# Graph attention over 3125 nodes and 53125 edges sorted by destination

A Trainium2 kernel in raw Bass, and a series of changes to it. Each change is traced through the code, then its result is given.

The kernel sorts the edges by destination node, runs one attention layer over the sorted edges and then two further attention layers, with sums gathered in PSUM. The sort counts edges in a table `H` of 32 high digits by 128 low digits: one-hot operands go through 104 groups of accumulating matmuls, and the prefix sums of `H` are copied to `Hs` beside two extra columns that hold each row's tile count and first tile. A second loop over the same groups uses `KEYS` and `LOOK` matmuls to give each edge its rank and its row's values, from which `rows_vector` computes the target row for the scatter that `scatter0_gpsimd` issues. Every engine has its own program, and named semaphores such as `s_oh`, `s_ohu`, `s_look` and `s_first` order the engines and free the double buffers. Many tiles share bytes of `arena` and `work`, so several waits exist only to keep a later tile from overwriting one still being read.

## The inputs

The reference program's inputs, by name, type and shape:

~~~text
x: float32 [3125, 64]
src: int32 [53125]
dst: int32 [53125]
edge_attr_8: float32 [53125, 8]
L0_gnn_Wq: float32 [64, 64]
L0_gnn_bq: float32 [64]
L0_gnn_Wk: float32 [64, 64]
L0_gnn_bk: float32 [64]
L0_gnn_Wv: float32 [64, 64]
L0_gnn_bv: float32 [64]
L0_gnn_Wo: float32 [64, 64]
L0_gnn_bo: float32 [64]
L1_gnn_W_P_w: float32 [64, 128]
L1_gnn_W_P_b: float32 [128]
L1_gnn_W_pos: float32 [1, 128]
L1_gnn_qT: float32 [2, 128, 128]
L1_gnn_kT: float32 [2, 128, 128]
L1_gnn_vT: float32 [2, 128, 128]
L1_gnn_ln_scale: float32 [2, 128]
L1_gnn_ln_bias: float32 [2, 128]
L1_gnn_inv_w: float32 [128, 64]
L1_gnn_inv_b: float32 [64]
~~~

## The kernel

This version passes the check below. Parts that the changes do not touch are left out, as marked.

~~~python
import itertools
from contextlib import ExitStack
import concourse.bass as bass
from concourse import mybir
P = 128
N = 3125
E = 53125
D0, H0 = 64, 8
DM, H1 = 128, 4
LAYERS = 2
NB = -(-N // P)
NPAD = NB * P
TG = 4
SLOTS = 4
RING = 10
HI = 32
W0P = 2 + H0
VW0 = 96
PB = 512 // VW0
NP = -(-NB // PB)
BIG = 1.0e38
CB = 4
EC = -(-E // P)
TAIL = E - (EC - 1) * P
EG = 4
NEG = EC // EG
QUAD = 4
SIZES = [1, 3] + [QUAD] * 24 + [3, 1]
ENDS = list(itertools.accumulate(SIZES))
NQ = len(SIZES)
T = 440
NG = T // TG
BC = 8
FAR = -1000
CLAMPED = "the vector engine clamps the block numbers to the last block"
PC = EC // 4
STEPS = 3
CG = EC // EG
INV = 2
FREE = 68
HEAD = 8
AHEAD = 4
LATE = 10
LOW = 2048
C = -(-NB // CB)
OWN = [(c, range(c * CB, min(c * CB + CB, NB))) for c in range(C)]
FIRST = [OWN[C - 1]] + OWN[:C - 1]
assert (2 + AHEAD) * EG * P // 2 <= (NP - 1) * T
assert NB % CB == 1 and N % P and ENDS[-1] == NEG and NPAD - N < P
assert T * P + P > E + NB * (P - 1) and T % BC == 0 and BC % TG == 0
assert EC % 4 == 0 and PC % EG == 0 and T * (LOW - 1) < 1 << 24 and NPAD * P < LOW * LOW and T <= 512
def turned_groups(g):
    per, first = 4 * (2 * NB + 1) // STEPS // 4, 4 * NG // 4
    at = lambda n: min(CG, max(0, (n - per) * CG // (first - per - 3)))
    return range(at(g), at(g + 1))
assert turned_groups(NG - 4).stop == CG and 4 <= INV * EG // 2
assert all(m // (PC // EG) < (g + 1) * STEPS // (2 * NB + 1) for g in range(NG) for m in turned_groups(g))
def build(nc, x, src, dst, edge_attr, wq, bq, wk, bk, wv, bv, wo, bo, wp, wpb, wpos, qT, kT, vT,
          ln_scale, ln_bias, inv_w, inv_b, out):
    f32, i32, f16, bf16 = mybir.dt.float32, mybir.dt.int32, mybir.dt.float16, mybir.dt.bfloat16
    ALU = mybir.AluOpType
    ACT = mybir.ActivationFunctionType
    AX = mybir.AxisListType
    ds = bass.ds
    ctx = ExitStack()
    with ctx:
        def sb(name, shape, dt=f32):
            return ctx.enter_context(nc.sbuf_tensor(name, shape, dt))
        def dram(name, shape, dt=f32):
            return nc.dram_tensor(name, shape, dt, kind="Internal").ap()
        def sem(name):
            return ctx.enter_context(nc.semaphore(name))
        def sems(name, n):
            return [sem(f"{name}{k}") for k in range(n)]
# ... lines 75 to 105 left out
        def taker(tensor, taken):
            at = [taken]
            def take(*shape, dt=f32):
                size = 1
                for n in shape:
                    size *= n
                words = size if dt in (f32, i32) else -(-size // 2)
                ap = tensor[:, at[0]:at[0] + words]
                at[0] += words
                if dt is not f32:
                    ap = ap.bitcast(dt)[:, 0:size]
                if len(shape) == 2:
                    ap = ap.rearrange("p (a b) -> p a b", a=shape[0])
                if len(shape) == 3:
                    ap = ap.rearrange("p (a b c) -> p a b c", a=shape[0], b=shape[1])
                return ap
            return take
        take = taker(arena, 18944)
        src1, dst1 = take(EC, dt=i32), take(EC, dt=i32)
        digit_i = take(EC, dt=i32)
        khi, klo = take(EC, dt=f16), take(EC, dt=f16)
        keyc = take(EC)
        A16 = take(2, EG, HI, dt=f16)
        B16 = take(2, EG, P, dt=f16)
        AT = take(2, EG, P)[0:HI]
        diag = take(2 * EG, P, dt=f16)
        zeros16 = take(P, dt=f16)
        Hs = take(2, P + 2)[0:HI]
        more = take(2 * QUAD * EG * 2).rearrange("p (q c k) -> p q c k", q=2, k=2)
        scr, scr2 = take(2, 2, 2 * P), take(2, 2, P)
        rank, first = take(QUAD, EG), take(QUAD, EG)
        place, ratio, lane, over = (take(QUAD * EG) for _ in range(4))
        lane_i = take(QUAD * EG, dt=i32)
        cnt, incl, seed = take(P)[0:HI], take(P)[0:HI], take(P)[0:HI]
        look = take(4)[0:HI]
        per_lane = take(QUAD * EG)
        tiles_i = take(2, dt=i32)[0:HI, 0:1]
        tiles_f, ends0 = (take(1)[0:HI] for _ in range(2))
        ge0_all = take(T)
        ge0, klo_f = ge0_all[0:HI], ge0_all[:, 0:EC]
        step0_all = take(NP - 1, T)
        step0 = step0_all[32:33]
        near_low = step0_all.rearrange("p a b -> p (a b)")[:, 0:(2 + AHEAD) * EG * P // 2].bitcast(f16).rearrange(
            "p (b j e) -> p b j e", b=2 + AHEAD, j=EG)
        near16, low16 = near_low[:, 0:2, :, :], near_low[:, 2:2 + AHEAD, :, :]
        high16 = take(AHEAD, EG, HI, dt=f16)
        attr = work[:, P:P + EC * H0].rearrange("p (a b) -> p a b", a=EC)
        kvst = attr.rearrange("p a b -> p (a b)")[:, 0:NB * 2 * D0].rearrange("p (a b) -> p a b", a=NB)
# ... lines 154 to 180 left out
        RT = take(2, TG * P)
# ... lines 182 to 215 left out
        R = sb("R", [P, SLOTS, TG, P])
# ... lines 217 to 223 left out
        CH = NB * H0 // 2
# ... lines 225 to 230 left out
        PS = ctx.enter_context(nc.psum_tensor("PS", [P, 8 * 512], f32))
# ... lines 232 to 238 left out
        s_v = sem("s_v")
        s_key = sem("s_key")
        s_oh = sem("s_oh")
        s_ohu = sem("s_ohu")
        s_far = sem("s_far")
        s_low = sem("s_low")
        s_scan = sem("s_scan")
        s_tiles = sem("s_tiles")
        s_starts = sem("s_starts")
        s_seed = sem("s_seed")
        s_look0 = sem("s_look0")
        s_ge0 = sem("s_ge0")
        s_blk0 = sem("s_blk0")
# ... lines 252 to 304 left out
        s_carry = sem("s_carry")
        s_carries = sem("s_carries")
        s_shift = sem("s_shift")
        s_ex = sem("s_ex")
        s_clear0 = sem("s_clear0")
        s_R0 = sem("s_R0")
        s_vw0 = sem("s_vw0")
        s_wb = sem("s_wb")
        s_sum0 = sem("s_sum0")
        s_o = sem("s_o")
        s_rows = sem("s_rows")
        s_xb = sem("s_xb")
        s_out = sem("s_out")
# ... lines 318 to 352 left out
        def vstep(ins):
            vcount[0] += 1
            ins.then_inc(s_v, 1)
            nc.vector.wait_ge(s_v, vcount[0])
        def vlag(ins):
            vcount[0] += 1
            ins.then_inc(s_v, 1)
            nc.vector.wait_ge(s_v, vcount[0] - 1)
        def since(eng, semaphore, value):
            if value > 0:
                eng.wait_ge(semaphore, value)
        H = banks[0][0:HI, 0:P]
        KEYS = [banks[2 + n][:, 0:2 * P] for n in range(2)]
        LOOK = [banks[4 + n][:, 0:2 * (P + 2)].rearrange("p (j e) -> p j e", j=2) for n in range(2)]
        ATP = banks[6].bitcast(f16)[0:HI, 0:EG * P].rearrange("p (j e) -> p j e", j=EG)
        STARTS = banks[7][0:HI, 0:1]
        BLOCKS0 = banks[7][:, 0:T]
        SPAN = banks[7][0:1, 480:480 + HI]
        COUNTS, BEFORE = banks[7][:, 0:NB], banks[7][:, 32:32 + NB]
        BLOCKS1 = banks[7][:, 0:T]
        def loads_sync(sp):
            most = (EC - 1) * P
            sp.wait_ge(s_tail, 1)
            for to, at in ((src1, src), (dst1, dst)):
                sp.dma_start(to[:, 0:EC - 1], at[0:most].rearrange("(p t) -> p t", p=P)).then_inc(s_ends, 16)
                sp.dma_start(to[0:TAIL, EC - 1:EC], at[most:E].rearrange("(p t) -> p t", t=1)
                             ).then_inc(s_ends, 16)
# ... lines 380 to 393 left out
        iota_l = iota16[:, :].unsqueeze(1).to_broadcast([P, EG, P])
        def highs(to, g):
            cols = slice(g * EG, g * EG + EG)
            return nc.vector.tensor_tensor(to, iota_h, khi[:, cols].unsqueeze(2).to_broadcast([P, EG, HI]),
                                           ALU.is_equal)
        def lows(to, g):
            cols = slice(g * EG, g * EG + EG)
            return nc.vector.tensor_tensor(to, iota_l, klo[:, cols].unsqueeze(2).to_broadcast([P, EG, P]),
                                           ALU.is_equal)
        def onehots(g, b):
            highs(A16[:, b, :, :], g)
            lows(B16[:, b, :, :], g).then_inc(s_oh, 1)
        def keys_vector(dve):
            dve.wait_ge(s_ends, 64)
            vstep(nc.vector.tensor_scalar(digit_i, dst1, 7, None, ALU.logical_shift_right))
            vstep(nc.vector.tensor_copy(khi, digit_i))
            vstep(nc.vector.tensor_scalar(digit_i, dst1, P - 1, None, ALU.bitwise_and))
            vstep(nc.vector.tensor_copy(klo, digit_i))
            nc.vector.tensor_copy(klo_f, digit_i)
            nc.vector.tensor_scalar(keyc, dst1, -2048.0, None, ALU.add).then_inc(s_key, 1)
        def payload_gpsimd(gp):
            gp.wait_ge(s_ends, 64)
            gp.wait_ge(s_attr, 32)
            gp.wait_ge(s_fill, 16)
            nc.gpsimd.tensor_scalar(S0[:, 0:EC, 0:1], dst1.unsqueeze(2), 1.0, None, ALU.add)
            nc.gpsimd.tensor_copy(S0[:, 0:EC, 1:2].bitcast(i32), src1.unsqueeze(2)).then_inc(s_pay, 1)
            nc.gpsimd.tensor_copy(S0[:, 0:EC - 1, 2:W0P], attr[:, 0:EC - 1, :])
            nc.gpsimd.tensor_copy(S0[0:TAIL, EC - 1, 2:W0P], attr[0:TAIL, EC - 1, :]).then_inc(s_paya, 1)
        def sort_vector(dve):
            for g in range(NEG):
                since(dve, s_ohu, g - AHEAD + 1)
                done = highs(high16[:, g % AHEAD, :, :], g)
                if g % 3 < 2:
                    done = lows(low16[:, g % AHEAD, :, :], g)
                done.then_inc(s_oh, 1)
            dve.wait_ge(s_ohu, NEG)
            vstep(nc.vector.tensor_copy(cnt, H))
            vstep(nc.vector.tensor_tensor_scan(incl, ones[0:HI, :], cnt, 0.0, ALU.mult, ALU.add))
            nc.vector.tensor_tensor(seed, incl, cnt, ALU.subtract).then_inc(s_seed, 1)
            vstep(nc.vector.tensor_scalar(tiles_i, incl[:, P - 1:P], float(P - 1), None, ALU.add))
            vstep(nc.vector.tensor_scalar(tiles_i, tiles_i, 7, None, ALU.logical_shift_right))
            nc.vector.tensor_copy(tiles_f, tiles_i).then_inc(s_tiles, 1)
            onehots(0, 0)
            dve.wait_ge(s_tiles, 1)
            for n in range(2):
                nc.vector.tensor_scalar(Hs[:, n, P:P + 1], tiles_f, 1.0, None, ALU.max)
            dve.wait_ge(s_starts, 1)
            for n in range(2):
                nc.vector.tensor_copy(Hs[:, n, P + 1:P + 2], STARTS)
            nc.vector.tensor_copy(look[:, 1:2], STARTS).then_inc(s_look0, 1)
            for g in range(NEG):
                if g == LATE:
                    dve.wait_ge(s_look0, 1)
                    vstep(nc.vector.tensor_tensor(ends0, look[:, 1:2], tiles_f, ALU.add))
                    nc.vector.tensor_scalar(ge0, iota_t[0:HI, :], ends0, None, ALU.is_ge).then_inc(s_ge0, 1)
                if g == LATE + 2:
                    tables0_vector(dve)
                q = next(n for n, end in enumerate(ENDS) if g < end)
                b, s = g % 2, g - ENDS[q] + SIZES[q]
                if g + 1 < NEG:
                    dve.wait_ge(s_h, g * (EG // 2) + 1)
                    since(dve, s_first, g * (EG // 2))
                    onehots(g + 1, 1 - b)
                for j in range(EG):
                    c = g * EG + j
                    u, k = c // 2, c % 2
                    if k == 0:
                        since(dve, s_first, u - 1)
                        dve.wait_ge(s_bc, u + 1)
                    nc.vector.scalar_tensor_tensor(
                        scr[:, u % 2, k, 0:(k + 1) * P], KEYS[u % 2][:, 0:(k + 1) * P], keyc[:, c:c + 1],
                        ones_below[:, (1 - k) * P:2 * P], ALU.is_equal, ALU.mult,
                        accum_out=rank[:, s, j:j + 1])
                    if k == 0:
                        dve.wait_ge(s_look, u + 1)
                    nc.vector.scalar_tensor_tensor(
                        scr2[:, u % 2, k, :], LOOK[u % 2][:, k, 0:P], 1.0, B16[:, b, j, :], ALU.mult, ALU.mult,
                        accum_out=first[:, s, j:j + 1])
                    if k == 1:
                        nc.vector.tensor_copy(more[:, q % 2, s * EG + j - 1:s * EG + j + 1, :],
                                              LOOK[u % 2][:, :, P:P + 2]).then_inc(s_first, 1)
                if g + 1 == ENDS[q]:
                    rows_vector(dve, q)
        def rows_vector(dve, q):
            n, last = SIZES[q] * EG, ENDS[q] * EG
            counts, starts = more[:, q % 2, 0:n, 0], more[:, q % 2, 0:n, 1]
            at, share, ln, ov, recip = place[:, 0:n], ratio[:, 0:n], lane[:, 0:n], over[:, 0:n], per_lane[:, 0:n]
            dve.wait_ge(s_first, last // 2)
            vstep(nc.vector.tensor_tensor(at, rank.rearrange("p a b -> p (a b)")[:, 0:n],
                                          first.rearrange("p a b -> p (a b)")[:, 0:n], ALU.add))
            vstep(nc.vector.reciprocal(recip, counts))
            vstep(nc.vector.scalar_tensor_tensor(share, at, 0.5, recip, ALU.add, ALU.mult))
            vstep(nc.vector.tensor_copy(lane_i[:, 0:n], share))
            vstep(nc.vector.tensor_copy(ln, lane_i[:, 0:n]))
            vstep(nc.vector.tensor_tensor(ov, ln, share, ALU.is_gt))
            vstep(nc.vector.tensor_tensor(ln, ln, ov, ALU.subtract))
            vstep(nc.vector.scalar_tensor_tensor(ov, ln, 1.0, counts, ALU.mult, ALU.mult))
            vstep(nc.vector.scalar_tensor_tensor(ln, ln, float(T), ov, ALU.mult, ALU.subtract))
            vstep(nc.vector.tensor_tensor(ln, ln, starts, ALU.add))
            nc.vector.tensor_tensor(rows0[:, last - n:last], ln, at, ALU.add).then_inc(s_row, 1)
            dve.wait_ge(s_row, q + 1)
        def tables0_vector(dve):
            dve.wait_ge(s_blk0, 1)
            vstep(nc.vector.tensor_scalar(blk_bc, BLOCKS0, float(NB - 1), None, ALU.min))
            nc.vector.tensor_copy(blk0, blk_bc[0:1, :])
            for k in range(NP - 1):
                done = nc.vector.tensor_scalar(step0[:, k, :], blk_bc[32:33, :], float(PB * (k + 1)), float(512 - PB * VW0),
                                               ALU.is_ge, ALU.mult)
            vstep(done)
            for k in range(1, NP - 1):
                vstep(nc.vector.tensor_tensor(step0[:, 0, :], step0[:, 0, :], step0[:, k, :], ALU.add))
            vstep(nc.vector.scalar_tensor_tensor(off0, blk_bc[32:33, :], float(VW0), step0[:, 0, :], ALU.mult,
                                                 ALU.add))
            nc.vector.tensor_copy(span0[:, :], SPAN).then_inc(s_span, 1)
            vstep(nc.vector.tensor_scalar(blk_bc, blk_bc, float(P), 1.0, ALU.mult, ALU.add))
        def sort_tensor(pe):
            nc.tensor.matmul(H, zeros16[:, 0:HI], zeros16, start=True, stop=True, skip_group_check=True)
            def count(high, low):
                return nc.tensor.matmul(H, high, low, start=False, stop=True, skip_group_check=True)
            for g in range(NEG):
                pe.wait_ge(s_oh, g + 1)
                k = g // 3
                if g % 3 == 2:
                    pe.wait_ge(s_low, k + 1)
                for j in range(EG):
                    done = count(high16[:, g % AHEAD, j, :],
                                 near16[:, k % 2, j, :] if g % 3 == 2 else low16[:, g % AHEAD, j, :])
                done.then_inc(s_ohu, 1)
            pe.wait_ge(s_seed, 1)
            nc.tensor.matmul(H, ident[0:HI, 0:HI], seed, start=True, stop=True,
                             skip_group_check=True).then_inc(s_h, 1)
            pe.wait_ge(s_tiles, 1)
            nc.tensor.matmul(STARTS, above[0:HI, 0:HI], tiles_f, start=True, stop=True).then_inc(s_starts, 1)
            def transposes(g, b):
                pe.wait_ge(s_oh, NEG + g + 1)
                since(pe, s_ats, g)
                for j in range(EG):
                    done = nc.tensor.transpose(ATP[:, j, :], A16[:, b, j, :], ident16[:, :])
                done.then_inc(s_at, 1)
            pe.wait_ge(s_look0, 1)
            transposes(0, 0)
            for g in range(NEG):
                b = g % 2
                if g == LATE + 1:
                    nc.tensor.matmul(SPAN, look[:, 1:2], ident[0:HI, 0:HI], start=True, stop=True)
                    pe.wait_ge(s_ge0, 1)
                    nc.tensor.matmul(BLOCKS0, ones[0:HI, :], ge0, start=True, stop=True).then_inc(s_blk0, 1)
                pe.wait_ge(s_ats, g + 1)
                for k in range(EG // 2):
                    u = g * (EG // 2) + k
                    n = u % 2
# ... lines 545 to 549 left out
                    at = (2 * u) % (2 * EG)
                    nc.tensor.matmul(KEYS[n], ones16[:, :], diag[:, at:at + 2, :].rearrange("p a e -> p (a e)"),
                                     start=True, stop=True).then_inc(s_bc, 1)
                    for j in range(2):
                        done = nc.tensor.matmul(LOOK[n][:, j, :], AT[:, b, 2 * k + j, :], Hs[:, n, :],
                                                start=True, stop=True)
                    done.then_inc(s_look, 1)
                    if g + 1 < NEG and k == 0:
                        transposes(g + 1, 1 - b)
        def lows_scalar(act):
            act.wait_ge(s_key, 1)
            for k in range(NEG // 3):
                since(act, s_ohu, 3 * (k - 1))
                for j in range(EG):
                    c = (3 * k + 2) * EG + j
                    done = nc.scalar.activation(near16[:, k % 2, j, :], iota16[:, :], ACT.Abs, scale=-1.0,
                                                bias=klo_f[:, c:c + 1])
                done.then_inc(s_far, 1)
                act.wait_ge(s_far, k + 1)
                nc.scalar.activation(near16[:, k % 2, :, :], near16[:, k % 2, :, :], ACT.Relu, scale=-1.0,
                                     bias=ones[:, 0:1]).then_inc(s_low, 1)
        def sort_scalar(act):
            act.wait_ge(s_key, 1)
            def diagonals(u):
                for c in (2 * u, 2 * u + 1):
                    done = nc.scalar.activation(diag[:, c % (2 * EG), :], ident16[:, :], ACT.Copy,
                                                scale=keyc[:, c:c + 1])
                done.then_inc(s_diag, 1)
            def transposed(g, b):
                act.wait_ge(s_at, g + 1)
                nc.scalar.copy(AT[:, b, :, :], ATP).then_inc(s_ats, 1)
            def table(n, slot):
                act.wait_ge(s_h, n)
                nc.scalar.copy(Hs[:, slot, 0:P], H).then_inc(s_hs, 1)
            for u in range(EG // 2):
                diagonals(u)
            table(1, 0)
            transposed(0, 0)
            for g in range(NEG):
                for k in range(EG // 2):
                    u = g * (EG // 2) + k
                    if u + 1 < EC // 2:
                        since(act, s_look, u)
                        table(u + 2, (u + 1) % 2)
                    if g + 1 < NEG:
                        since(act, s_bc, u - 1)
                        diagonals(u + EG // 2)
                if g + 1 < NEG:
                    transposed(g + 1, 1 - g % 2)
        def scatter0_gpsimd(gp, q):
            gp.wait_ge(s_row, q + 1)
            for c in range((ENDS[q] - SIZES[q]) * EG, ENDS[q] * EG):
                n = P if c < EC - 1 else TAIL
                gp.indirect_dma_start(
                    out=sorted_d, out_offset=bass.IndirectOffsetOnAxis(ap=rows0[0:n, c:c + 1], axis=0),
                    in_=S0[0:n, c, :], in_offset=None).then_inc(s_sc0, 16)
        def scatters_gpsimd(gp):
            gp.wait_ge(s_fill, 16)
            gp.wait_ge(s_pay, 1)
            gp.wait_ge(s_paya, 1)
            for q in range(NQ):
                scatter0_gpsimd(gp, q)
        def group_vector(dve):
            dve.wait_ge(s_pay, 1)
            vstep(nc.vector.tensor_scalar(word_i, src1, 7, None, ALU.logical_shift_right))
            vstep(nc.vector.tensor_copy(blk_f, word_i))
            vstep(nc.vector.tensor_scalar(word_i, src1, P - 1, None, ALU.bitwise_and))
            vstep(nc.vector.scalar_tensor_tensor(place_f, dst1, float(P), word_i, ALU.mult, ALU.add))
            vstep(nc.vector.tensor_scalar(back1[:, :], src1, float(NPAD), None, ALU.is_lt))
            vstep(nc.vector.scalar_tensor_tensor(place1, place_f, 1.0, back1[:, :], ALU.add, ALU.mult))
            vstep(nc.vector.tensor_scalar(word_i, place1, LOW - 1, None, ALU.bitwise_and))
            vstep(nc.vector.tensor_copy(low1[:, :], word_i))
            vstep(nc.vector.tensor_scalar(word_i, place1, LOW.bit_length() - 1, None, ALU.logical_shift_right))
            vstep(nc.vector.tensor_copy(high1[:, :], word_i))
            nc.vector.memset(ones1, 1.0)
            for b in range(NB):
                done = nc.vector.tensor_scalar(A1[:, b, :], blk_f, float(b), None, ALU.is_equal, ALU.add,
                                               accum_out=tot1[:, b:b + 1])
            done.then_inc(s_tot1, 1)
            dve.wait_ge(s_cnt1, 1)
            vstep(nc.vector.tensor_scalar(cnt1_i, COUNTS, float(P - 1), None, ALU.add))
            vstep(nc.vector.tensor_scalar(cnt1_i, cnt1_i, 7, None, ALU.logical_shift_right))
            vstep(nc.vector.tensor_copy(cnt1, cnt1_i))
            vstep(nc.vector.tensor_tensor_scan(end1, ones[:, 0:NB], cnt1, 0.0, ALU.mult, ALU.add))
            vstep(nc.vector.tensor_tensor(base1, end1, cnt1, ALU.subtract))
            vstep(nc.vector.scalar_tensor_tensor(base1, base1, float(P), BEFORE, ALU.mult, ALU.add))
            vstep(nc.vector.tensor_scalar(base1, base1, -1.0, None, ALU.add))
            vstep(nc.vector.scalar_tensor_tensor(sel1, end1[0:NB, :], 1.0, ident[0:NB, 0:NB], ALU.mult,
                                                 ALU.mult, accum_out=endp1))
            nc.vector.tensor_scalar(ge1, iota_t[0:NB, :], endp1, None, ALU.is_ge).then_inc(s_ge1, 1)
            dve.wait_ge(s_blk1, 1)
            vstep(nc.vector.tensor_scalar(blk1, BLOCKS1[64:65, :], float(NB - 1), None, ALU.min))
# ... lines 642 to 681 left out
        STAIRS = [banks[2 + n][:, 0:T] for n in range(2)]
# ... lines 683 to 722 left out
        def gstep(ins):
            gcount[0] += 1
            ins.then_inc(s_g, 1)
            nc.gpsimd.wait_ge(s_g, gcount[0])
        def constants_gpsimd(gp):
            kw = dict(allow_small_or_imprecise_dtypes=True)
            nc.gpsimd.memset(src1[:, EC - 1:EC], NPAD)
            nc.gpsimd.memset(dst1[:, EC - 1:EC], NPAD).then_inc(s_tail, 1)
            nc.gpsimd.memset(xs[:, NB - 1:NB, :], 0.0).then_inc(s_zero, 1)
            nc.gpsimd.iota(diff, [[1, P]], base=0, channel_multiplier=-1, **kw)
            nc.gpsimd.iota(iota[:, :], [[1, P]], base=0, channel_multiplier=0, **kw)
            nc.gpsimd.iota(iota16[:, :], [[1, P]], base=0, channel_multiplier=0, **kw)
            nc.gpsimd.iota(iota_t, [[1, T]], base=0, channel_multiplier=0, **kw).then_inc(s_const, 1)
            nc.gpsimd.memset(eps[:, :], 1e-6).then_inc(s_zero, 1)
            gstep(nc.gpsimd.memset(S0[:, :, :], 0.0))
            nc.gpsimd.memset(S0[:, :, 0:1], float(FAR)).then_inc(s_pat, 1)
        def constants_vector(dve):
            nc.vector.memset(ones, 1.0)
            nc.vector.memset(ones16[:, :], 1.0)
            nc.vector.memset(zeros16, 0.0)
            dve.wait_ge(s_const, 1)
            nc.vector.tensor_scalar(ident[:, :], diff, 0.0, None, ALU.is_equal)
            nc.vector.tensor_scalar(ident16[:, :], diff, 0.0, None, ALU.is_equal)
            nc.vector.tensor_scalar(below[:, :], diff, 0.0, None, ALU.is_lt)
            nc.vector.tensor_scalar(after[:, :], diff, 1.0, None, ALU.is_equal)
            nc.vector.tensor_scalar(node[:, :], diff[:, 0:1], -1.0, None, ALU.mult)
            nc.vector.tensor_scalar(above[:, :], diff, 0.0, None, ALU.is_gt).then_inc(s_mask, 1)
            dve.wait_ge(s_mask, 1)
        def load_weights(sp):
            def w(dst_ap, src_ap):
                sp.dma_start(dst_ap, src_ap).then_inc(s_w, 16)
                wcount[0] += 16
# ... lines 755 to 774 left out
        def load_x(sp):
            sp.wait_ge(s_zero, 1)
            full = (NB - 1) * P
            sp.dma_start(xs[:, 0:NB - 1, :], x[0:full].rearrange("(b p) c -> p b c", p=P)).then_inc(s_x, 16)
            sp.dma_start(xs[0:N - full, NB - 1, :], x[full:N]).then_inc(s_x, 16)
        def norm_vector(dve, n, dev_h, dev_sq):
# ... lines 781 to 791 left out
            vstep(nc.vector.tensor_tensor(dev_h, dev_h,
                                          var[:, :].unsqueeze(2).to_broadcast([P, NB, D0]), ALU.mult))
            nc.vector.tensor_scalar(dev_h, dev_h, 0.0, None, ALU.max).then_inc(s_hn, 1)
        def norm_scalar(act, n):
            act.wait_ge(s_var, n + 1)
            nc.scalar.activation(var[:, :], var[:, :], ACT.Sqrt).then_inc(s_std, 1)
        def turned_scalar(act, n):
            for c, own in OWN:
                act.wait_ge(s_tp, n * C + c + 1)
                nc.scalar.copy(hT[0:D0, c * CB * P:(own[-1] + 1) * P],
                               banks[c][0:D0, 0:len(own) * P]).then_inc(s_ts, 1)
# ... lines 803 to 810 left out
        def project0_tensor(pe):
            pe.wait_ge(s_w, wcount[0])
            for b in range(NB):
                since(pe, s_pjs, b - 3)
                nc.tensor.matmul(banks[b % 4][:, 0:3 * D0], hT[0:D0 + 1, b * P:(b + 1) * P], W0[:, :], start=True,
                                 stop=True).then_inc(s_pj, 1)
        def project0_scalar(act):
            act.wait_ge(s_paya, 1)
            for b in range(NB):
                act.wait_ge(s_pj, b + 1)
                nc.scalar.copy(q0[:, b, :], banks[b % 4][:, 0:D0])
                nc.scalar.copy(kvst[:, b, :], banks[b % 4][:, D0:3 * D0]).then_inc(s_pjs, 1)
        def tables0_sync(sp):
            for c, own in OWN:
                sp.wait_ge(s_pjs, own[-1] + 1)
                sp.dma_start(kv0_d[own[0] * P:(own[-1] + 1) * P].rearrange("(b p) c -> p b c", p=P),
                             kvst[:, own[0]:own[-1] + 1, :]).then_inc(s_tab0, 16)
        def gather0_gpsimd(gp):
            gp.wait_ge(s_tab0, 16 * C)
            gp.wait_ge(s_head, 16)
            for g in range(NG):
                if g == HEAD:
                    gp.wait_ge(s_S, 16)
                since(gp, s_prod0, g - SLOTS + 1)
                since(gp, s_vc, g - SLOTS + 1)
                for j in range(TG):
                    t = g * TG + j
                    gp.indirect_dma_start(
                        out=kv_near[:, g % SLOTS, j, :], out_offset=None, in_=kv0_d,
                        in_offset=bass.IndirectOffsetOnAxis(ap=S0[:, t, 1:2].bitcast(i32), axis=0)
                    ).then_inc(s_kv0[g % SLOTS], 16)
        def seg0_vector(dve):
            dve.wait_ge(s_head, 16)
            dve.wait_ge(s_S, 16)
            nodes = S0[:, :, 0:1].rearrange("p t w -> p (t w)")
            nc.vector.tensor_tensor(seg0[:, :], nodes, blk_bc, ALU.subtract).then_inc(s_seg0, 1)
            dve.wait_ge(s_seg0, 1)
            vstep(nc.vector.tensor_tensor(gate0[:, 1:T], nodes[:, 1:T], nodes[:, 0:T - 1], ALU.is_equal))
# ... lines 849 to 860 left out
        def seg0_sync(sp):
            sp.wait_ge(s_t0s, 1)
            sp.dma_start(segT0_d.rearrange("(a p) e -> p a e", a=4), segT).then_inc(s_t0d, 16)
            sp.wait_ge(s_t0d, 16)
        def spread0_sync(sp):
            for u in range(T // BC):
                since(sp, s_RT0, (u - 3) * (BC // TG))
                sp.dma_start(segb[:, u % 4, :], segT0_d[u * BC:(u + 1) * BC, :].rearrange("t e -> (t e)")
                             .partition_broadcast(P)).then_inc(s_segb0[u % 4], 16)
        def a_vector(dve):
            def one_hot_t(g):
# ... lines 872 to 875 left out
                nc.vector.tensor_scalar(RT[:, g % 2, :], segb[:, u % 4, at:at + TG * P], node[:, 0:1], None,
                                        ALU.is_equal).then_inc(s_RT0, 1)
            one_hot_t(0)
            dve.wait_ge(s_span, 1)
# ... lines 880 to 905 left out
        def load_tensor(table, g, most):
            _, got = nc.values_load_multi_w_load_instructions(
                table[:, g * TG:(g + 1) * TG], min_val=0, max_val=most, engines=[mybir.EngineType.PE],
                skip_runtime_bounds_check_because=CLAMPED)
            return got
# ... lines 911 to 930 left out
        LGT = S0[:, :, 2:W0P].rearrange("p t h -> p h t")
        places0 = []
        def load_spans():
            _, got = nc.values_load_multi_w_load_instructions(
                span0[0:1, 0:NB + 1], min_val=0, max_val=T, engines=[mybir.EngineType.DVE])
            places0.extend(got)
        def runs(source_f, source_b):
            for h in range(H0):
                nc.vector.tensor_tensor_scan(fwd[:, h, 1:T + 1], gate0[:, 0:T], source_f[:, h, :], -BIG, ALU.min,
                                             ALU.max)
                done = nc.vector.tensor_tensor_scan(bwd[:, h, T:0:-1], gate0[:, T:0:-1], source_b[:, h, ::-1], -BIG,
                                                    ALU.min, ALU.max)
            vstep(done)
        def max_vector(dve):
            dve.wait_ge(s_vc, NG)
            dve.wait_ge(s_gate, 1)
            dve.wait_ge(s_lg0, NG)
            for n in range(2):
                nc.vector.memset(banks[n], 0.0)
            nodes = S0[:, :, 0:1].rearrange("p t w -> p w t")
            for line in (fwd, bwd):
                nc.vector.tensor_copy(line[:, H0:H0 + 1, 1:T + 1], nodes)
                nc.vector.memset(line[:, :, 0:1], -BIG)
                nc.vector.memset(line[:, :, T + 1:T + 2], -BIG)
            runs(LGT, LGT)
# ... lines 956 to 967 left out
            dve.wait_ge(s_lines, 2)
            nc.vector.memset(banks[4], 0.0).then_inc(s_clear0, 1)
            last_f, first_b, one, joined = (lines[:, k, :, :] for k in range(4))
            vstep(nc.vector.tensor_tensor(link, one, joined, ALU.min))
# ... lines 972 to 995 left out
            vstep(nc.vector.tensor_tensor(fwd[:, 0:H0, 1:T + 1], fwd[:, 0:H0, 1:T + 1],
                                          bwd[:, 0:H0, 1:T + 1], ALU.max))
            nc.vector.tensor_tensor(LGT, LGT, fwd[:, 0:H0, 1:T + 1], ALU.subtract).then_inc(s_shift, 1)
        def max_tensor(pe):
            pe.wait_ge(s_ends_l, 1)
# ... lines 1001 to 1018 left out
        def max_scalar(act):
# ... lines 1020 to 1025 left out
            at = S0[:, :, 2:W0P]
            nc.scalar.activation(at, at, ACT.Exp).then_inc(s_ex, 1)
            act.wait_ge(s_ex, 1)
        def b_vector(dve):
# ... lines 1030 to 1044 left out
        def b_scalar(act):
            for g in range(NG):
                since(act, s_sum0, g - 1)
                nc.scalar.copy(vw0[:, g % 2, :, D0:D0 + H0], S0[:, g * TG:(g + 1) * TG, 2:W0P]).then_inc(s_wb, 1)
        def b_tensor(pe):
            pe.wait_ge(s_clear0, 1)
            for g in range(NG):
                places = load_tensor(off0, g, NP * 512 - VW0)
# ... lines 1053 to 1059 left out
        PARTS = [(banks[n][:, 0:(min(n * PB + PB, NB) - n * PB) * VW0].rearrange("p (b c) -> p b c", c=VW0),
# ... lines 1061 to 1080 left out
        def ones_gpsimd(gp):
            gp.wait_ge(s_shift, 1)
            nc.gpsimd.memset(hT[D0:D0 + 2, :], 1.0).then_inc(s_rows, 1)
        def out_tensor(pe):
            pe.wait_ge(s_rows, 1)
# ... lines 1086 to 1095 left out
        def seg1_sync(sp):
            sp.wait_ge(s_t1s, 1)
            sp.dma_start(segT1_d.rearrange("(a p) e -> p a e", a=4), segT).then_inc(s_t1d, 16)
            sp.wait_ge(s_t1d, 16)
# ... lines 1100 to 1154 left out
        NUM = PS[:, 0:NB * DM].rearrange("p (b c) -> p b c", c=DM)
        rden1 = rden[:, :, :].rearrange("p b h -> p (b h)")[:, 0:NB * H1]
        rden1_h = rden1.rearrange("p (b h) -> p b h", h=H1)
        DEN = PS[:, NB * DM:NB * (DM + H1)]
# ... lines 1159 to 1163 left out
        def gather1_gpsimd(gp, l):
            if l == 0:
                gp.wait_ge(s_S1, 1)
            gp.wait_ge(s_tab1, 16 * C * (l + 1))
            for g in range(NG):
                n = l * NG + g
                s = n % RING
                since(gp, s_vw1, n - RING + 1)
                for j in range(TG):
                    t = g * TG + j
                    gp.indirect_dma_start(
                        out=ring[s][:, j, :], out_offset=None, in_=kv1_d[l],
                        in_offset=bass.IndirectOffsetOnAxis(ap=S1[:, t, 1:2], axis=0)).then_inc(s_kv1[s], 16)
        def c_vector(dve, l):
            def one_hot_t(g):
# ... lines 1179 to 1184 left out
                nc.vector.tensor_scalar(RT[:, g % 2, :], segb[:, (n // (BC // TG)) % 4, at:at + TG * P],
                                        node[:, 0:1], None, ALU.is_equal).then_inc(s_RT1, 1)
            def logits(g):
                n = l * NG + g
# ... lines 1189 to 1200 left out
                nc.vector.tensor_scalar(red[:, g % 2, 0:TG * H1], red[:, g % 2, 0:TG * H1], -10.0, 10.0,
                                        ALU.max, ALU.min).then_inc(s_clip1, 1)
            def weigh(g):
                n = l * NG + g
# ... lines 1205 to 1246 left out
        def c_tensor(pe, l):
            blocks = [None] * 3
            def load(g):
                _, blocks[g % 3] = nc.values_load_multi_w_load_instructions(
                    blk1[:, g * TG:(g + 1) * TG], min_val=0, max_val=NB - 1, engines=[mybir.EngineType.PE],
                    skip_runtime_bounds_check_because=CLAMPED)
# ... lines 1253 to 1261 left out
            def sums(g):
# ... lines 1263 to 1266 left out
                for j in range(TG):
                    nc.tensor.matmul(PS[:, ds(blocks[g % 3][j] * DM, DM)], R[:, s, j, :], vw[:, n % 3, j, :],
                                     start=False, stop=True, skip_group_check=True)
                    done = nc.tensor.matmul(PS[:, ds(blocks[g % 3][j] * H1 + NB * DM, H1)], R[:, s, j, :],
                                            wts[:, n % 3, j, :], start=False, stop=True, skip_group_check=True)
                done.then_inc(s_sum1, 1)
            pe.wait_ge(s_clear, l + 1)
            load(0)
# ... lines 1275 to 1281 left out
        def post_vector(dve, l):
# ... lines 1283 to 1306 left out
            def output(i, c, own):
                lo, hi = own[0], own[-1] + 1
                dve.wait_ge(s_fin, i + 1)
                nc.vector.tensor_tensor(xs[:, lo:hi, :], xs[:, lo:hi, :],
                                        banks[6 + i % 2][:, 0:(hi - lo) * D0].rearrange("p (b c) -> p b c", c=D0),
                                        ALU.add).then_inc(s_add, 1)
            dve.wait_ge(s_sum1, (l + 1) * NG)
            vstep(nc.vector.tensor_scalar(rden1, DEN, 1e-8, None, ALU.add))
            vstep(nc.vector.reciprocal(rden1, rden1))
# ... lines 1316 to 1389 left out
        def _(sp):
            loads_sync(sp)
            tables0_sync(sp)
            sorted_sync(sp)
            seg0_sync(sp)
            spread0_sync(sp)
            tables1_sync(sp, 0)
            seg1_sync(sp)
            spread1_sync(sp, 0, range(T // BC))
            spread1_sync(sp, 1, range(4))
            tables1_sync(sp, 1)
            spread1_sync(sp, 1, range(4, T // BC))
            for i, (c, own) in enumerate(FIRST):
                sp.wait_ge(s_add, i + 1)
                lo, hi = own[0] * P, min((own[-1] + 1) * P, N)
                if hi % P:
                    sp.dma_start(out[lo:hi], xs[0:hi - lo, own[0], :]).then_inc(s_out, 16)
                else:
                    sp.dma_start(out[lo:hi].rearrange("(b p) c -> p b c", p=P),
                                 xs[:, own[0]:own[-1] + 1, :]).then_inc(s_out, 16)
            sp.wait_ge(s_out, 16 * C)
        @block.gpsimd
        def _(gp):
            constants_gpsimd(gp)
            payload_gpsimd(gp)
            scatters_gpsimd(gp)
            gather0_gpsimd(gp)
            ones_gpsimd(gp)
            for l in range(LAYERS):
                gather1_gpsimd(gp, l)
        @block.vector
        def _(dve):
            constants_vector(dve)
            keys_vector(dve)
            sort_vector(dve)
            dve.wait_ge(s_x, 32)
            norm_vector(dve, 0, hs_early, sq_early)
            group_vector(dve)
            seg0_vector(dve)
            a_vector(dve)
            max_vector(dve)
            b_vector(dve)
            out0_vector(dve)
            norm_vector(dve, 1, hs, sq)
            dve.wait_ge(s_w, wcount[0])
            nc.vector.tensor_tensor(xs[:, :, :], xs[:, :, :], invb[:, :].unsqueeze(1).to_broadcast([P, NB, D0]),
                                    ALU.add).then_inc(s_xb, 1)
            embed_vector(dve)
            seg1_vector(dve)
            for l in range(LAYERS):
                clear_vector(dve, l)
                c_vector(dve, l)
                dve.wait_ge(s_xb, 1)
                post_vector(dve, l)
        @block.scalar
        def _(act):
            lows_scalar(act)
            sort_scalar(act)
            norm_scalar(act, 0)
            turned_scalar(act, 0)
            project0_scalar(act)
            a_scalar(act)
            max_scalar(act)
            b_scalar(act)
            turned_scalar(act, 1)
            norm_scalar(act, 1)
            turned_scalar(act, 2)
            embed_scalar(act)
            for l in range(LAYERS):
                c_scalar(act, l)
                post_scalar(act, l)
        @block.tensor
        def _(pe):
            pe.wait_ge(s_mask, 1)
            pe.wait_ge(s_zero, 2)
            sort_tensor(pe)
            turned_tensor(pe, 0, hs_early)
            project0_tensor(pe)
            pe.wait_ge(s_pjs, NB)
            group_tensor(pe)
            seg_tensor(pe, seg0, s_seg0, s_t0)
            a_tensor(pe)
            max_tensor(pe)
            b_tensor(pe)
            turned_tensor(pe, 1, hs)
            out_tensor(pe)
            turned_tensor(pe, 2, hs)
            embed_tensor(pe)
            pe.wait_ge(s_qkv, NB)
            seg_tensor(pe, seg1, s_seg1, s_t1)
            for l in range(LAYERS):
                c_tensor(pe, l)
                post_tensor(pe, l)
_INS = ['x', 'src', 'dst', 'edge_attr_8', 'L0_gnn_Wq', 'L0_gnn_bq', 'L0_gnn_Wk', 'L0_gnn_bk', 'L0_gnn_Wv',
# ... lines 1484 to 1486 left out
def kernel(**inputs):
# ... lines 1488 to 1493 left out
    for name in _INS:
        a = _np.ascontiguousarray(inputs[name])
        arrays[f"in_{name}_dram"] = a
        args.append(nc.dram_tensor(f"in_{name}_dram", a.shape, _mybir.dt.from_np(a.dtype), kind="ExternalInput").ap())
    args.append(nc.dram_tensor("out_0_dram", (N, D0), _mybir.dt.from_np(_np.dtype("float32")),
# ... lines 1499 to 1503 left out
~~~

## The check

Each version is built for the chip and then run in the instruction-level simulator with its race detector on. The run must end, and the outputs must be finite and agree with the reference within bounds. A version can fail by a data race (a PSUM bank conflict among them), a semaphore race, a deadlock, NaN or inf, wrong values, a read of memory that it has not written, or a refusal by the build. The simulator fills memory that was never written with NaN and refuses most reads of bytes that still belong to an earlier tile.

## Change 1, to the kernel above

~~~diff
--- before.py
+++ after.py
@@ -46,6 +46,7 @@
 OWN = [(c, range(c * CB, min(c * CB + CB, NB))) for c in range(C)]
 FIRST = [OWN[C - 1]] + OWN[:C - 1]
 assert (2 + AHEAD) * EG * P // 2 <= (NP - 1) * T
+assert NEG % 4 == 0 and AHEAD == 4
 assert NB % CB == 1 and N % P and ENDS[-1] == NEG and NPAD - N < P
 assert T * P + P > E + NB * (P - 1) and T % BC == 0 and BC % TG == 0
 assert EC % 4 == 0 and PC % EG == 0 and T * (LOW - 1) < 1 << 24 and NPAD * P < LOW * LOW and T <= 512
@@ -143,6 +144,7 @@
         tiles_f, ends0 = (take(1)[0:HI] for _ in range(2))
         ge0_all = take(T)
         ge0, klo_f = ge0_all[0:HI], ge0_all[:, 0:EC]
+        khi_f = back1[:, :]
         step0_all = take(NP - 1, T)
         step0 = step0_all[32:33]
         near_low = step0_all.rearrange("p a b -> p (a b)")[:, 0:(2 + AHEAD) * EG * P // 2].bitcast(f16).rearrange(
@@ -242,6 +244,7 @@
         s_ohu = sem("s_ohu")
         s_far = sem("s_far")
         s_low = sem("s_low")
+        s_high = sem("s_high")
         s_scan = sem("s_scan")
         s_tiles = sem("s_tiles")
         s_starts = sem("s_starts")
@@ -406,6 +409,7 @@
         def keys_vector(dve):
             dve.wait_ge(s_ends, 64)
             vstep(nc.vector.tensor_scalar(digit_i, dst1, 7, None, ALU.logical_shift_right))
+            nc.vector.tensor_copy(khi_f, digit_i)
             vstep(nc.vector.tensor_copy(khi, digit_i))
             vstep(nc.vector.tensor_scalar(digit_i, dst1, P - 1, None, ALU.bitwise_and))
             vstep(nc.vector.tensor_copy(klo, digit_i))
@@ -421,11 +425,9 @@
             nc.gpsimd.tensor_copy(S0[0:TAIL, EC - 1, 2:W0P], attr[0:TAIL, EC - 1, :]).then_inc(s_paya, 1)
         def sort_vector(dve):
             for g in range(NEG):
-                since(dve, s_ohu, g - AHEAD + 1)
-                done = highs(high16[:, g % AHEAD, :, :], g)
-                if g % 3 < 2:
-                    done = lows(low16[:, g % AHEAD, :, :], g)
-                done.then_inc(s_oh, 1)
+                if g % 4 < 3:
+                    since(dve, s_ohu, g - AHEAD + 1)
+                    lows(low16[:, g % AHEAD, :, :], g).then_inc(s_oh, 1)
             dve.wait_ge(s_ohu, NEG)
             vstep(nc.vector.tensor_copy(cnt, H))
             vstep(nc.vector.tensor_tensor_scan(incl, ones[0:HI, :], cnt, 0.0, ALU.mult, ALU.add))
@@ -511,13 +513,15 @@
             def count(high, low):
                 return nc.tensor.matmul(H, high, low, start=False, stop=True, skip_group_check=True)
             for g in range(NEG):
-                pe.wait_ge(s_oh, g + 1)
-                k = g // 3
-                if g % 3 == 2:
+                pe.wait_ge(s_high, g + 1)
+                k = g // 4
+                if g % 4 < 3:
+                    pe.wait_ge(s_oh, 3 * k + g % 4 + 1)
+                else:
                     pe.wait_ge(s_low, k + 1)
                 for j in range(EG):
                     done = count(high16[:, g % AHEAD, j, :],
-                                 near16[:, k % 2, j, :] if g % 3 == 2 else low16[:, g % AHEAD, j, :])
+                                 near16[:, k % 2, j, :] if g % 4 == 3 else low16[:, g % AHEAD, j, :])
                 done.then_inc(s_ohu, 1)
             pe.wait_ge(s_seed, 1)
             nc.tensor.matmul(H, ident[0:HI, 0:HI], seed, start=True, stop=True,
@@ -525,12 +529,11 @@
             pe.wait_ge(s_tiles, 1)
             nc.tensor.matmul(STARTS, above[0:HI, 0:HI], tiles_f, start=True, stop=True).then_inc(s_starts, 1)
             def transposes(g, b):
-                pe.wait_ge(s_oh, NEG + g + 1)
+                pe.wait_ge(s_oh, 3 * NEG // 4 + g + 1)
                 since(pe, s_ats, g)
                 for j in range(EG):
                     done = nc.tensor.transpose(ATP[:, j, :], A16[:, b, j, :], ident16[:, :])
                 done.then_inc(s_at, 1)
-            pe.wait_ge(s_look0, 1)
             transposes(0, 0)
             for g in range(NEG):
                 b = g % 2
@@ -558,10 +561,10 @@
                         transposes(g + 1, 1 - b)
         def lows_scalar(act):
             act.wait_ge(s_key, 1)
-            for k in range(NEG // 3):
-                since(act, s_ohu, 3 * (k - 1))
+            for k in range(NEG // 4):
+                since(act, s_ohu, 4 * (k - 1))
                 for j in range(EG):
-                    c = (3 * k + 2) * EG + j
+                    c = (4 * k + 3) * EG + j
                     done = nc.scalar.activation(near16[:, k % 2, j, :], iota16[:, :], ACT.Abs, scale=-1.0,
                                                 bias=klo_f[:, c:c + 1])
                 done.then_inc(s_far, 1)
@@ -596,6 +599,17 @@
                         diagonals(u + EG // 2)
                 if g + 1 < NEG:
                     transposed(g + 1, 1 - g % 2)
+        def highs_gpsimd(gp):
+            gp.wait_ge(s_key, 1)
+            for g in range(NEG):
+                since(gp, s_ohu, g - AHEAD + 1)
+                for j in range(EG):
+                    c = g * EG + j
+                    done = nc.gpsimd.tensor_scalar(high16[:, g % AHEAD, j, :], iota16[:, 0:HI], khi_f[:, c:c + 1],
+                                                   None, ALU.is_equal)
+                done.then_inc(s_high, 1)
+                if g == NEG // 2:
+                    payload_gpsimd(gp)
         def scatter0_gpsimd(gp, q):
             gp.wait_ge(s_row, q + 1)
             for c in range((ENDS[q] - SIZES[q]) * EG, ENDS[q] * EG):
@@ -1411,7 +1425,7 @@
         @block.gpsimd
         def _(gp):
             constants_gpsimd(gp)
-            payload_gpsimd(gp)
+            highs_gpsimd(gp)
             scatters_gpsimd(gp)
             gather0_gpsimd(gp)
             ones_gpsimd(gp)
~~~

The change moves the counting phase's high one-hots to the GpSimd engine through `khi_f` and `s_high`, regroups the low ones by four, runs `payload_gpsimd` midway, and drops the PE wait on `s_look0`. Two things are to be checked: whether every `LOOK` matmul is ordered after the vector engine's writes to `Hs` columns `P` and `P + 1`, and whether `khi_f` holds the high digits throughout `highs_gpsimd`.

In `sort_vector`, `onehots(0, 0)` raises `s_oh` to 78 + 1 = 79. Only behind it does the vector engine write columns 128 and 129 of `Hs`, from `tiles_f` and `STARTS`, and the copy into `look[:, 1:2]` then raises `s_look0`. On PE, `transposes(0, 0)` waits for `s_oh` at `3 * NEG // 4 + g + 1` = 79. The scalar engine's `diagonals`, `table(1, 0)` and `transposed(0, 0)` wait for `s_key`, `s_h` and `s_at`.

The vector engine's next signals to PE come too late. The `s_oh` of `onehots(1, 1)` is awaited in `transposes(1, 1)`, behind the first `LOOK` pair, and `s_first` itself needs `s_look` at 1. So the two matmuls of `u` = 0 read all 130 columns of `Hs[:, 0, :]` unordered against those writes.

`keys_vector` fills `khi_f` before `s_key`. `group_vector` rewrites `back1` only behind `dve.wait_ge(s_ohu, NEG)`, hence behind 104 `s_high` increments. The digits hold, but the race on `Hs` remains.

Verdict: it fails with a data race.

Result: the version failed with a data race.

~~~text
RaceCondition: Single-core race (core 0)
READ(arena) without proper synchronization with prior op WRITE(arena) which is DVE instruction #103, but this READ is only synchronized with DVE instructions through #102.
Prior Instruction I-6876 : DVE TensorScalarPtr wait:S[s_tiles]>=1 out=[dt.float32@arena_set+23392:[[28416, 32], [1, 1]]] in=[dt.float32@arena_set+25642:[[28416, 32], [1, 1]], 1] op0=AluOpType.max reverse0=False op1=AluOpType.bypass reverse1=False apply_transpose=False is_tensor_scalar_addr=False is_scalar_tensor_tensor=False is_tensor_tensor_scan=False negate_second_output=False 
[cut]
~~~

## Change 2, to the kernel above

~~~diff
--- before.py
+++ after.py
@@ -25,13 +25,14 @@
 EG = 4
 NEG = EC // EG
 QUAD = 4
-SIZES = [1, 3] + [QUAD] * 24 + [3, 1]
+SIZES = [1, 1, 2, 2, 3] + [QUAD] * 23 + [2, 1]
 ENDS = list(itertools.accumulate(SIZES))
 NQ = len(SIZES)
 T = 440
 NG = T // TG
 BC = 8
 FAR = -1000
+WHOLE = 1.5 * 2 ** 23
 CLAMPED = "the vector engine clamps the block numbers to the last block"
 PC = EC // 4
 STEPS = 3
@@ -40,7 +41,7 @@
 FREE = 68
 HEAD = 8
 AHEAD = 4
-LATE = 10
+LATE = 72
 LOW = 2048
 C = -(-NB // CB)
 OWN = [(c, range(c * CB, min(c * CB + CB, NB))) for c in range(C)]
@@ -130,20 +131,18 @@
         AT = take(2, EG, P)[0:HI]
         diag = take(2 * EG, P, dt=f16)
         zeros16 = take(P, dt=f16)
-        Hs = take(2, P + 2)[0:HI]
-        more = take(2 * QUAD * EG * 2).rearrange("p (q c k) -> p q c k", q=2, k=2)
+        Hs = take(2, P + 3)[0:HI]
+        more = take(2 * QUAD * EG * 3).rearrange("p (q c k) -> p q c k", q=2, k=3)
         scr, scr2 = take(2, 2, 2 * P), take(2, 2, P)
         rank, first = take(QUAD, EG), take(QUAD, EG)
-        place, ratio, lane, over = (take(QUAD * EG) for _ in range(4))
-        lane_i = take(QUAD * EG, dt=i32)
+        place, ratio, lane = (take(QUAD * EG) for _ in range(3))
         cnt, incl, seed = take(P)[0:HI], take(P)[0:HI], take(P)[0:HI]
         look = take(4)[0:HI]
-        per_lane = take(QUAD * EG)
         tiles_i = take(2, dt=i32)[0:HI, 0:1]
         tiles_f, ends0 = (take(1)[0:HI] for _ in range(2))
         ge0_all = take(T)
         ge0, klo_f = ge0_all[0:HI], ge0_all[:, 0:EC]
-        step0_all = take(NP - 1, T)
+        step0_all = take(4, T)
         step0 = step0_all[32:33]
         near_low = step0_all.rearrange("p a b -> p (a b)")[:, 0:(2 + AHEAD) * EG * P // 2].bitcast(f16).rearrange(
             "p (b j e) -> p b j e", b=2 + AHEAD, j=EG)
@@ -308,6 +307,8 @@
         s_ex = sem("s_ex")
         s_clear0 = sem("s_clear0")
         s_R0 = sem("s_R0")
+        s_dist0 = sem("s_dist0")
+        s_Rl0 = sem("s_Rl0")
         s_vw0 = sem("s_vw0")
         s_wb = sem("s_wb")
         s_sum0 = sem("s_sum0")
@@ -363,7 +364,7 @@
                 eng.wait_ge(semaphore, value)
         H = banks[0][0:HI, 0:P]
         KEYS = [banks[2 + n][:, 0:2 * P] for n in range(2)]
-        LOOK = [banks[4 + n][:, 0:2 * (P + 2)].rearrange("p (j e) -> p j e", j=2) for n in range(2)]
+        LOOK = [banks[4 + n][:, 0:2 * (P + 3)].rearrange("p (j e) -> p j e", j=2) for n in range(2)]
         ATP = banks[6].bitcast(f16)[0:HI, 0:EG * P].rearrange("p (j e) -> p j e", j=EG)
         STARTS = banks[7][0:HI, 0:1]
         BLOCKS0 = banks[7][:, 0:T]
@@ -435,11 +436,13 @@
             nc.vector.tensor_copy(tiles_f, tiles_i).then_inc(s_tiles, 1)
             onehots(0, 0)
             dve.wait_ge(s_tiles, 1)
+            vstep(nc.vector.tensor_scalar(look[:, 0:1], tiles_f, 1.0, None, ALU.max))
             for n in range(2):
-                nc.vector.tensor_scalar(Hs[:, n, P:P + 1], tiles_f, 1.0, None, ALU.max)
+                nc.vector.reciprocal(Hs[:, n, P:P + 1], look[:, 0:1])
+                nc.vector.tensor_scalar(Hs[:, n, P + 1:P + 2], look[:, 0:1], -1.0, float(T), ALU.mult, ALU.add)
             dve.wait_ge(s_starts, 1)
             for n in range(2):
-                nc.vector.tensor_copy(Hs[:, n, P + 1:P + 2], STARTS)
+                nc.vector.tensor_copy(Hs[:, n, P + 2:P + 3], STARTS)
             nc.vector.tensor_copy(look[:, 1:2], STARTS).then_inc(s_look0, 1)
             for g in range(NEG):
                 if g == LATE:
@@ -471,25 +474,20 @@
                         accum_out=first[:, s, j:j + 1])
                     if k == 1:
                         nc.vector.tensor_copy(more[:, q % 2, s * EG + j - 1:s * EG + j + 1, :],
-                                              LOOK[u % 2][:, :, P:P + 2]).then_inc(s_first, 1)
+                                              LOOK[u % 2][:, :, P:P + 3]).then_inc(s_first, 1)
                 if g + 1 == ENDS[q]:
                     rows_vector(dve, q)
         def rows_vector(dve, q):
             n, last = SIZES[q] * EG, ENDS[q] * EG
-            counts, starts = more[:, q % 2, 0:n, 0], more[:, q % 2, 0:n, 1]
-            at, share, ln, ov, recip = place[:, 0:n], ratio[:, 0:n], lane[:, 0:n], over[:, 0:n], per_lane[:, 0:n]
+            recip, rest, starts = (more[:, q % 2, 0:n, k] for k in range(3))
+            at, share, ln = place[:, 0:n], ratio[:, 0:n], lane[:, 0:n]
             dve.wait_ge(s_first, last // 2)
             vstep(nc.vector.tensor_tensor(at, rank.rearrange("p a b -> p (a b)")[:, 0:n],
                                           first.rearrange("p a b -> p (a b)")[:, 0:n], ALU.add))
-            vstep(nc.vector.reciprocal(recip, counts))
-            vstep(nc.vector.scalar_tensor_tensor(share, at, 0.5, recip, ALU.add, ALU.mult))
-            vstep(nc.vector.tensor_copy(lane_i[:, 0:n], share))
-            vstep(nc.vector.tensor_copy(ln, lane_i[:, 0:n]))
-            vstep(nc.vector.tensor_tensor(ov, ln, share, ALU.is_gt))
-            vstep(nc.vector.tensor_tensor(ln, ln, ov, ALU.subtract))
-            vstep(nc.vector.scalar_tensor_tensor(ov, ln, 1.0, counts, ALU.mult, ALU.mult))
-            vstep(nc.vector.scalar_tensor_tensor(ln, ln, float(T), ov, ALU.mult, ALU.subtract))
-            vstep(nc.vector.tensor_tensor(ln, ln, starts, ALU.add))
+            nc.vector.scalar_tensor_tensor(share, at, 0.5, recip, ALU.add, ALU.mult)
+            vstep(nc.vector.tensor_tensor(at, at, starts, ALU.add))
+            vstep(nc.vector.tensor_scalar(ln, share, -0.5, WHOLE, ALU.add, ALU.add))
+            vstep(nc.vector.scalar_tensor_tensor(ln, ln, -WHOLE, rest, ALU.add, ALU.mult))
             nc.vector.tensor_tensor(rows0[:, last - n:last], ln, at, ALU.add).then_inc(s_row, 1)
             dve.wait_ge(s_row, q + 1)
         def tables0_vector(dve):
@@ -734,6 +732,7 @@
             nc.gpsimd.iota(iota16[:, :], [[1, P]], base=0, channel_multiplier=0, **kw)
             nc.gpsimd.iota(iota_t, [[1, T]], base=0, channel_multiplier=0, **kw).then_inc(s_const, 1)
             nc.gpsimd.memset(eps[:, :], 1e-6).then_inc(s_zero, 1)
+            gp.wait_ge(s_key, 1)
             gstep(nc.gpsimd.memset(S0[:, :, :], 0.0))
             nc.gpsimd.memset(S0[:, :, 0:1], float(FAR)).then_inc(s_pat, 1)
         def constants_vector(dve):
~~~

The change carries reciprocal, remainder and start through `Hs`, shortens `rows_vector` by rounding with `WHOLE`, alters `SIZES` and `LATE`, and delays the `S0` memsets until `s_key`. Two things are to be checked: whether `share` reads `at` before `starts` is added and `ln` becomes the exact integer lane, and whether `s_key` can reach 1 without anything `constants_gpsimd` issues after that wait.

`nc.vector.scalar_tensor_tensor(share, at, 0.5, recip, ALU.add, ALU.mult)` stands directly before the instruction that adds `starts` to `at`. The Trainium skill's PSUM page calls the vector queue strict FIFO, so the adder is issued behind the instruction that reads `at`, though no wait stands between these two, and the `vstep` on the adder stands before `ln` reads `share`.

`at` is an integer below 128 times the row's tile count, which is at most 416. `share` is therefore below 128 and at least 0.5/416, about 0.0012, from any integer, far above fp32 rounding error. Adding -0.5 and `WHOLE` = 12582912 lands between 2^23 and 2^24, where fp32 spacing is 1, so rounding yields the floor. Subtracting `WHOLE` is exact, and lane times `rest` = `T` - count, plus `at` and `starts`, is the same row as before.

`s_key` is raised by `keys_vector`, which needs `s_const` through `constants_vector` and `s_ends` at 64, four loads of 16 behind `s_tail`. `constants_gpsimd` raises `s_tail` and `s_const` before `gp.wait_ge(s_key, 1)`, so no circle forms.

Verdict: it passes the check.

Result: the version passed the check.

## Change 3, to the kernel above

~~~diff
--- before.py
+++ after.py
@@ -46,6 +46,7 @@
 OWN = [(c, range(c * CB, min(c * CB + CB, NB))) for c in range(C)]
 FIRST = [OWN[C - 1]] + OWN[:C - 1]
 assert (2 + AHEAD) * EG * P // 2 <= (NP - 1) * T
+assert NEG % 4 == 0 and AHEAD == 4
 assert NB % CB == 1 and N % P and ENDS[-1] == NEG and NPAD - N < P
 assert T * P + P > E + NB * (P - 1) and T % BC == 0 and BC % TG == 0
 assert EC % 4 == 0 and PC % EG == 0 and T * (LOW - 1) < 1 << 24 and NPAD * P < LOW * LOW and T <= 512
@@ -143,6 +144,7 @@
         tiles_f, ends0 = (take(1)[0:HI] for _ in range(2))
         ge0_all = take(T)
         ge0, klo_f = ge0_all[0:HI], ge0_all[:, 0:EC]
+        khi_f = back1[:, :]
         step0_all = take(NP - 1, T)
         step0 = step0_all[32:33]
         near_low = step0_all.rearrange("p a b -> p (a b)")[:, 0:(2 + AHEAD) * EG * P // 2].bitcast(f16).rearrange(
@@ -242,6 +244,7 @@
         s_ohu = sem("s_ohu")
         s_far = sem("s_far")
         s_low = sem("s_low")
+        s_high = sem("s_high")
         s_scan = sem("s_scan")
         s_tiles = sem("s_tiles")
         s_starts = sem("s_starts")
@@ -421,11 +424,9 @@
             nc.gpsimd.tensor_copy(S0[0:TAIL, EC - 1, 2:W0P], attr[0:TAIL, EC - 1, :]).then_inc(s_paya, 1)
         def sort_vector(dve):
             for g in range(NEG):
-                since(dve, s_ohu, g - AHEAD + 1)
-                done = highs(high16[:, g % AHEAD, :, :], g)
-                if g % 3 < 2:
-                    done = lows(low16[:, g % AHEAD, :, :], g)
-                done.then_inc(s_oh, 1)
+                if g % 4 < 3:
+                    since(dve, s_ohu, g - AHEAD + 1)
+                    lows(low16[:, g % AHEAD, :, :], g).then_inc(s_oh, 1)
             dve.wait_ge(s_ohu, NEG)
             vstep(nc.vector.tensor_copy(cnt, H))
             vstep(nc.vector.tensor_tensor_scan(incl, ones[0:HI, :], cnt, 0.0, ALU.mult, ALU.add))
@@ -511,13 +512,15 @@
             def count(high, low):
                 return nc.tensor.matmul(H, high, low, start=False, stop=True, skip_group_check=True)
             for g in range(NEG):
-                pe.wait_ge(s_oh, g + 1)
-                k = g // 3
-                if g % 3 == 2:
+                pe.wait_ge(s_high, g + 1)
+                k = g // 4
+                if g % 4 < 3:
+                    pe.wait_ge(s_oh, 3 * k + g % 4 + 1)
+                else:
                     pe.wait_ge(s_low, k + 1)
                 for j in range(EG):
                     done = count(high16[:, g % AHEAD, j, :],
-                                 near16[:, k % 2, j, :] if g % 3 == 2 else low16[:, g % AHEAD, j, :])
+                                 near16[:, k % 2, j, :] if g % 4 == 3 else low16[:, g % AHEAD, j, :])
                 done.then_inc(s_ohu, 1)
             pe.wait_ge(s_seed, 1)
             nc.tensor.matmul(H, ident[0:HI, 0:HI], seed, start=True, stop=True,
@@ -525,7 +528,7 @@
             pe.wait_ge(s_tiles, 1)
             nc.tensor.matmul(STARTS, above[0:HI, 0:HI], tiles_f, start=True, stop=True).then_inc(s_starts, 1)
             def transposes(g, b):
-                pe.wait_ge(s_oh, NEG + g + 1)
+                pe.wait_ge(s_oh, 3 * NEG // 4 + g + 1)
                 since(pe, s_ats, g)
                 for j in range(EG):
                     done = nc.tensor.transpose(ATP[:, j, :], A16[:, b, j, :], ident16[:, :])
@@ -558,10 +561,10 @@
                         transposes(g + 1, 1 - b)
         def lows_scalar(act):
             act.wait_ge(s_key, 1)
-            for k in range(NEG // 3):
-                since(act, s_ohu, 3 * (k - 1))
+            for k in range(NEG // 4):
+                since(act, s_ohu, 4 * (k - 1))
                 for j in range(EG):
-                    c = (3 * k + 2) * EG + j
+                    c = (4 * k + 3) * EG + j
                     done = nc.scalar.activation(near16[:, k % 2, j, :], iota16[:, :], ACT.Abs, scale=-1.0,
                                                 bias=klo_f[:, c:c + 1])
                 done.then_inc(s_far, 1)
@@ -596,6 +599,17 @@
                         diagonals(u + EG // 2)
                 if g + 1 < NEG:
                     transposed(g + 1, 1 - g % 2)
+        def highs_gpsimd(gp):
+            gp.wait_ge(s_key, 1)
+            for g in range(NEG):
+                since(gp, s_ohu, g - AHEAD + 1)
+                for j in range(EG):
+                    c = g * EG + j
+                    done = nc.gpsimd.tensor_scalar(high16[:, g % AHEAD, j, :], iota16[:, 0:HI], khi_f[:, c:c + 1],
+                                                   None, ALU.is_equal)
+                done.then_inc(s_high, 1)
+                if g == NEG // 2:
+                    payload_gpsimd(gp)
         def scatter0_gpsimd(gp, q):
             gp.wait_ge(s_row, q + 1)
             for c in range((ENDS[q] - SIZES[q]) * EG, ENDS[q] * EG):
@@ -1411,7 +1425,7 @@
         @block.gpsimd
         def _(gp):
             constants_gpsimd(gp)
-            payload_gpsimd(gp)
+            highs_gpsimd(gp)
             scatters_gpsimd(gp)
             gather0_gpsimd(gp)
             ones_gpsimd(gp)
~~~

The change moves the counting phase's high one-hots to the GpSimd engine through `khi_f` and `s_high`, regroups the low ones by four, and runs `payload_gpsimd` midway. Two things are to be checked: whether `khi_f` holds the high digits of `dst1` when `highs_gpsimd` reads it, and whether the `s_oh`, `s_high` and `s_low` thresholds in `sort_tensor` match the increments for every group.

The diff adds `khi_f = back1[:, :]`, and `highs_gpsimd` compares `iota16[:, 0:HI]` with `khi_f[:, c:c + 1]` after `gp.wait_ge(s_key, 1)`. That semaphore is raised by the last instruction of `keys_vector`, which writes `digit_i`, `khi`, `digit_i` again, `klo`, `klo_f` and `keyc`. From `digit_i` the high digits are copied only to `khi`, a separate f16 tile.

The printed write to `back1` is the `ALU.is_lt` flag in `group_vector`, which the vector engine issues after `dve.wait_ge(s_ohu, NEG)`. That count needs 104 passes of `pe.wait_ge(s_high, g + 1)`, so all 416 reads of `khi_f` come before it. Already group 0 with `c` = 0 reads bytes that were never written.

The thresholds do agree. For `g` = 4k + r with r below 3, the vector engine has raised `s_oh` 3k + r + 1 times. The fourth group of each four waits for `s_low` at k + 1, up to 26, and `transposes` starts at 78 + 1. The counting is ordered, but it has no high digits to count.

Verdict: it reads memory that it has not written, or goes out of bounds.

Result: the version read memory that it had not written, or went out of bounds.

~~~text
RuntimeError: Attempt to read data for sbuf tensor back1 (id: 24) accessed memory that's uninitialized
~~~

## Change 4, to the kernel above

~~~diff
--- before.py
+++ after.py
@@ -530,11 +530,11 @@
                 for j in range(EG):
                     done = nc.tensor.transpose(ATP[:, j, :], A16[:, b, j, :], ident16[:, :])
                 done.then_inc(s_at, 1)
-            pe.wait_ge(s_look0, 1)
             transposes(0, 0)
             for g in range(NEG):
                 b = g % 2
                 if g == LATE + 1:
+                    pe.wait_ge(s_look0, 1)
                     nc.tensor.matmul(SPAN, look[:, 1:2], ident[0:HI, 0:HI], start=True, stop=True)
                     pe.wait_ge(s_ge0, 1)
                     nc.tensor.matmul(BLOCKS0, ones[0:HI, :], ge0, start=True, stop=True).then_inc(s_blk0, 1)
@@ -610,7 +610,6 @@
             for q in range(NQ):
                 scatter0_gpsimd(gp, q)
         def group_vector(dve):
-            dve.wait_ge(s_pay, 1)
             vstep(nc.vector.tensor_scalar(word_i, src1, 7, None, ALU.logical_shift_right))
             vstep(nc.vector.tensor_copy(blk_f, word_i))
             vstep(nc.vector.tensor_scalar(word_i, src1, P - 1, None, ALU.bitwise_and))
@@ -815,7 +814,6 @@
                 nc.tensor.matmul(banks[b % 4][:, 0:3 * D0], hT[0:D0 + 1, b * P:(b + 1) * P], W0[:, :], start=True,
                                  stop=True).then_inc(s_pj, 1)
         def project0_scalar(act):
-            act.wait_ge(s_paya, 1)
             for b in range(NB):
                 act.wait_ge(s_pj, b + 1)
                 nc.scalar.copy(q0[:, b, :], banks[b % 4][:, 0:D0])
~~~

The change moves the PE wait on `s_look0` to group `LATE + 1` and removes the waits on `s_pay` in `group_vector` and `s_paya` in `project0_scalar`. Two things are to be checked: whether every `LOOK` matmul is ordered after the vector engine's writes to `Hs` columns `P` and `P + 1`, and whether the `kvst` writes are ordered after `payload_gpsimd` reads `attr`.

`onehots(0, 0)` raises `s_oh` to 104 + 1 = 105, and it stands in `sort_vector` before both loops that write columns 128 and 129 of `Hs`; `s_look0` is raised after them. `transposes(0, 0)` waits for `s_oh` at `NEG + g + 1` = 105, and the moved wait stands at group 11. From `u` = 1 on the order survives, because `transposes(1, 1)` waits for `s_oh` at 106, raised behind the `Hs` writes. But that call comes after the `LOOK` pair of `u` = 0, and `s_first` needs `s_look` first. So these two matmuls read 130 columns of `Hs[:, 0, :]` while columns 128 and 129 may still be unwritten.

`kvst` covers the first 3200 of `attr`'s 3328 words per partition. `project0_scalar` now waits only for `s_pj`, and `project0_tensor` behind it only for `s_w` and `s_pjs`; neither awaits `s_paya`, raised after the last copy out of `attr`. On the printed lines that is a second fault, but PE reaches `project0_tensor` only after `sort_tensor`, so the race on `Hs` is met first.

Verdict: it fails with a data race.

Result: the version failed with a data race.

~~~text
RaceCondition: Single-core race (core 0)
READ(arena) without proper synchronization with prior op WRITE(arena) which is DVE instruction #198, but this READ is only synchronized with DVE instructions through #197.
Prior Instruction I-6479 : DVE TensorScalarPtr wait:S[s_tiles]>=1 out=[dt.float32@arena_set+23392:[[28416, 32], [1, 1]]] in=[dt.float32@arena_set+25642:[[28416, 32], [1, 1]], 1] op0=AluOpType.max reverse0=False op1=AluOpType.bypass reverse1=False apply_transpose=False is_tensor_scalar_addr=False is_scalar_tensor_tensor=False is_tensor_tensor_scan=False negate_second_output=False 
[cut]
~~~
